# A change to a kernel

A Trainium2 kernel in raw Bass. Each change is traced through the code before it is run; then its result is given, and at the end why.

## The inputs

The reference program's inputs, by name, type and shape:

~~~text
x: float32 [6250, 256]
src: int32 [206250]
dst: int32 [206250]
L0_gnn_W0: float32 [256, 256]
L0_gnn_b0: float32 [256]
L0_gnn_g0: float32 [256]
L0_gnn_bt0: float32 [256]
L0_gnn_W1: float32 [256, 256]
L0_gnn_b1: float32 [256]
L0_gnn_g1: float32 [256]
L0_gnn_bt1: float32 [256]
L0_ffn_gate_w: float32 [256, 16]
L0_ffn_gate_b: float32 [16]
L0_ffn_w1: float32 [16, 256, 512]
L0_ffn_b1: float32 [16, 512]
L0_ffn_w2: float32 [16, 512, 256]
L0_ffn_b2: float32 [16, 256]
L0_ffn_gamma: float32 [256]
L0_ffn_beta: float32 [256]
~~~

## The kernel

This version passes the check below. Parts that the changes do not touch are left out, as marked.

~~~python
from contextlib import ExitStack, contextmanager
import numpy as np
import concourse.bass as bass
from concourse import mybir
F32 = mybir.dt.float32
F32R = mybir.dt.float32r
BF16 = mybir.dt.bfloat16
FP16 = mybir.dt.float16
I32 = mybir.dt.int32
U32 = mybir.dt.uint32
U8 = mybir.dt.uint8
ALU = mybir.AluOpType
ACT = mybir.ActivationFunctionType
AX = mybir.AxisListType
P = 128
N = 6250
D = 256
NT = -(-N // P)
NPAD = NT * P
LAST = N - (NT - 1) * P
E = 206250
ROWS = -(-E // (P * P))
# ... lines 23 to 25 left out
BD = 2
SLOTS = P
REAL = SLOTS - BD
WIN = 8
BW = WIN // BD
WSLOTS = 3 * P
WT = 7
NBLK = WT * P * BW
KEYS = NT * BD
# ... lines 35 to 38 left out
NE = 16
FF = 512
# ... lines 41 to 44 left out
class Chain:
    def __init__(self, engine, sem):
        self.engine, self.sem, self.n = engine, sem, 0
    def __call__(self, ins):
        self.later(ins)
        self.engine.wait_ge(self.sem, self.n)
    def later(self, ins):
        self.n += 1
        ins.then_inc(self.sem, 1)
def edge_stage(nc, m, src, dst):
    with ExitStack() as ctx:
        def sb(name, shape, dt):
            return ctx.enter_context(nc.sbuf_tensor(name, shape, dt))
        def ps(name, shape):
            return ctx.enter_context(nc.psum_tensor(name, shape, F32))
# ... lines 60 to 67 stand in the diff
        row_i = sb("row_i", [P, WT, P], I32)
        cnt = sb("cnt", [P, WT], F32)
        win_start, win_start_i = sb("win_start", [P, WT], F32), sb("win_start_i", [P, WT], I32)
        win_i = sb("win_i", [P, WT, WSLOTS], I32)
        sub = sb("sub", [P, WT, BW], F32)
        start_i = sb("start_i", [P, WT, BW], I32)
# ... lines 74 to 100 stand in the diff
                sp.dma_start(m.codes.rearrange("(p c) -> p c", p=P), dst_i[:]).then_inc(s_codes, 16)
                sp.wait_ge(s_deg, 1)
                sp.dma_start(m.deg.rearrange("(w p d) -> p w d", p=P, d=WIN), deg[:]).then_inc(s_degd, 16)
# ... lines 104 to 113 stand in the diff
                    act.activation(lo[:, w % 2, :, :], lo_i[:, w, :, :], ACT.Copy).then_inc(s_lo, 1)
                    if w >= 1:
                        act.wait_ge(s_lo_t, w)
                        act.activation(block_columns(m.loT, w - 1), lt[(w - 1) % 2][:].rearrange("p (j b) -> p j b", j=BW), ACT.Copy).then_inc(s_ev2, 1)
                act.wait_ge(s_lo_t, WT)
                act.activation(block_columns(m.loT, WT - 1), lt[(WT - 1) % 2][:].rearrange("p (j b) -> p j b", j=BW), ACT.Copy).then_inc(s_ev2, 1)
# ... lines 120 to 130 stand in the diff
                for w in range(WT):
                    pool.iota(code[:, w, :, REAL:SLOTS], pattern=[[loop * BD, BW], [loop, BD]], base=loop * P * WIN * w,
                              channel_multiplier=loop * WIN).then_inc(s_const, 1)
                rows = m.codes.rearrange("(r c) -> r c", c=P)
                edges = m.codes.rearrange("(e o) -> e o", o=1)
                pool.wait_ge(s_codes, 16)
                pool.wait_ge(s_row, 1)
# ... lines 138 to 144 left out
                for w in range(WT):
                    pool.wait_ge(s_start, w + 1)
                    for j in range(BW):
                        pool.indirect_dma_start(out=code[:, w, j, 0:REAL], out_offset=None, in_=edges,
                                                in_offset=bass.IndirectOffsetOnAxis(ap=start_i[:, w, j:j + 1], axis=0)).then_inc(s_slots[w], 16)
            @block.vector
# ... lines 151 to 170 stand in the diff
                step(dve.tensor_scalar(row_i[:], row_i[:], CODE, None, ALU.arith_shift_right))
                for w in range(WT):
                    step(dve.tensor_scalar(below[:, 0:P], row_i[:, w, :], first[:, w, 0:1], 0.0, ALU.is_lt, ALU.add,
                                           accum_out=cnt[:, w:w + 1]))
                step(dve.scalar_tensor_tensor(out=win_start[:], in0=rowf[:], scalar=float(P), in1=cnt[:], op0=ALU.mult, op1=ALU.add))
                dve.tensor_copy(win_start_i[:], win_start[:]).then_inc(s_win, 1)
                step(dve.memset(sub[:], 0.0))
                for w in range(WT):
# ... lines 179 to 186 stand in the diff
                    dve.wait_ge(s_key_t, w + 1)
                    dve.tensor_scalar(block_columns(m.keyT, w), pt[w % 2][:].rearrange("p (j b) -> p j b", j=BW), 500.0, None,
                                      ALU.min).then_inc(s_ev, 1)
                for w in range(WT):
                    q = w % 2
                    dve.wait_ge(s_slots[w], 16 * BW)
# ... lines 193 to 209 stand in the diff
                step(dve.reduce_sum(sums[:, 0:1], deg[:].rearrange("p w d -> p (w d)"), AX.X))
                step(dve.tensor_scalar(over[:], deg[:].rearrange("p w d -> p (w d)"), 255.0, 0.0, ALU.is_gt, ALU.add,
                                       accum_out=sums[:, 1:2]))
# ... lines 213 to 230 stand in the diff
                    if w >= 2:
                        pe.wait_ge(s_ev2, w - 1)
                    for j in range(BW):
                        last = pe.transpose(lt[w % 2][:, j * P:(j + 1) * P], lo[:, w % 2, j, :], m.ident[:])
                    last.then_inc(s_lo_t, 1)
                    pe.wait_ge(s_keys, w + 1)
                    if w >= 2:
                        pe.wait_ge(s_ev, w - 1)
                    for j in range(BW):
# ... lines 240 to 246 stand in the diff
    def __init__(self, nc):
        self.nc, self.live = nc, []
    def __call__(self, name):
# ... lines 250 to 255 left out
def wait(engine, sem, value):
    if not isinstance(value, int) or value > 0:
        engine.wait_ge(sem, value)
def for_tiles(engine, body, total, unroll, first=None):
    first = unroll if first is None else first
# ... lines 261 to 269 left out
def dis_stage(nc, m):
    with ExitStack() as ctx:
        deg = ctx.enter_context(nc.sbuf_tensor("deg_rows", [NT, P], F32))
        root = ctx.enter_context(nc.sbuf_tensor("deg_root", [NT, P], F32))
        pt = ctx.enter_context(nc.psum_tensor("dis_ps", [P, NT], F32))
# ... lines 275 to 278 left out
            def _(sp):
                sp.dma_start(deg[:], m.deg[0:NPAD].rearrange("(t p) -> t p", p=P)).then_inc(s_in, 16)
            @block.scalar
            def _(act):
                act.wait_ge(s_in, 16)
                act.activation(root[:], deg[:], ACT.Sqrt).then_inc(s_root, 1)
            @block.vector
            def _(dve):
                dve.wait_ge(s_root, 1)
                dve.reciprocal(deg[:], root[:]).then_inc(s_inv, 1)
                dve.wait_ge(s_t, 1)
                dve.tensor_copy(m.dis[:], pt[:]).then_inc(s_done, 1)
            @block.tensor
            def _(pe):
                pe.wait_ge(s_inv, 1)
                pe.transpose(pt[:], deg[:], m.ident[0:NT, 0:NT]).then_inc(s_t, 1)
def project_pe(pe, t, r, m, s, w):
    pe.wait_ge(s.lhs, t + 1)
    wait(pe, s.hf, t - 1)
    for k in range(2):
        last = pe.matmul(s.hp_ps[r % 2][:, 0:D], s.lhs_t[r % 2][:, k, :], w[:, k, :], start=(k == 0), stop=(k == 1))
# ... lines 300 to 311 left out
def project_buffers(ctx, nc, m, tag):
    def sem(name):
        return m.sem(f"{name}{tag}")
    s = Names()
    s.lhs_t = [ctx.enter_context(nc.sbuf_tensor(f"lhs{tag}{i}", [P, 2, P], F32)) for i in range(2)]
# ... lines 317 to 325 left out
    RING = 4
    with ExitStack() as ctx:
        sem = m.sem
        def sb(name, shape, n):
            return [ctx.enter_context(nc.sbuf_tensor(f"{name}{i}", shape, F32)) for i in range(n)]
# ... lines 331 to 336 left out
        s_w, s_st, s_mv, s_root, s_rstd, s_xn, s_tr, s_zero, s_seen = (sem(n) for n in (
            "w0_in", "ln0_stats_ready", "ln0_mv_ready", "ln0_root_ready", "ln0_rstd_ready", "xn_ready", "xt_ready", "x_tail_zeroed", "ln0_stats_seen"))
# ... lines 339 to 422 left out
    def sem(name):
        return m.sem(f"{name}{tag}")
# ... lines 425 to 430 left out
    s.bias = bias
# ... lines 432 to 452 left out
        last = pe.transpose(s.zt_ps[r][:, c * P:(c + 1) * P], s.z_t[r][:, c * P:(c + 1) * P], m.ident[:])
# ... lines 454 to 467 left out
    at = t * size if isinstance(t, int) else engine.snap(engine.to_reg(t * size), min_val=0, max_val=store.shape[0] - size)
# ... lines 469 to 471 left out
    return value if isinstance(value, int) else engine.snap(engine.to_reg(value), min_val=0, max_val=1 << 20)
def tail_store(sp, t, r, m, s):
    at = tile_at(sp, m.zT, t, D, F32)
# ... lines 475 to 480 left out
    RING = 2
# ... lines 482 to 485 left out
        sem = m.sem
# ... lines 487 to 603 left out
            def _(pool):
                pool.memset(zero[:], 0.0).then_inc(s_zero, 1)
                pool.wait_ge(s_zero, 1)
                for g in range(MT // ROUND):
                    pool.dma_start(m.rows[g * ROUND * P:(g + 1) * ROUND * P, :].rearrange("(p n) d -> p n d", p=P),
                                   zero[:].unsqueeze(1).to_broadcast([P, ROUND, D])).then_inc(s_zeroed, 16)
                pool.wait_ge(s_zeroed, 16 * (MT // ROUND))
# ... lines 611 to 616 left out
    RING = 4
    with ExitStack() as ctx:
        def sb(name, shape, dt):
            return ctx.enter_context(nc.sbuf_tensor(name, shape, dt))
# ... lines 621 to 630 left out
            def _(sp):
                with when(sp, m, BAD):
                    sp.dma_start(code[:], m.codes.rearrange("(p c) -> p c", p=P)).then_inc(s_in, 16)
# ... lines 634 to 650 left out
            def _(pe):
                with when(pe, m, BAD):
                    def count(t, r, u):
                        pe.wait_ge(s_one, t + 1)
                        pe.matmul(total[:], lo1[r][:], hi1[r][:], start=isinstance(t, int) and t == 0,
                                  stop=isinstance(t, int) and t == CH - 1).then_inc(s_used, 1)
                    for_slots(pe, count, CH, RING)
            @block.scalar
            def _(act):
                with when(act, m, BAD):
                    act.wait_ge(s_used, CH)
                    act.activation(root[:], total[:], ACT.Sqrt, bias=m.ones[:, 0:1]).then_inc(s_root, 1)
def any_sums(nc, m, tag, bias):
    RING = 4
    with ExitStack() as ctx:
        def sb(name, shape, n, dt=F32):
            return [ctx.enter_context(nc.sbuf_tensor(f"{name}{tag}{i}", shape, dt)) for i in range(n)]
        def sem(name):
            return m.sem(f"{name}{tag}")
# ... lines 670 to 673 left out
        diag, equal = sb("any_diag", [P, P], 2), sb("any_equal", [P, P], 2)
        h_rows, sums, new = sb("any_h_rows", [P, D], RING), sb("any_sums", [P, D], RING), sb("any_new", [P, D], RING)
# ... lines 676 to 678 left out
        s_edges, s_split, s_row, s_now, s_diag, s_dst, s_equal, s_part, s_new, s_seen, s_seen2 = (sem(n) for n in (
            "any_edges_in", "any_edges_split", "any_row_ready", "any_now_ready", "any_diag_ready", "any_dst_rows_ready", "any_equal_ready",
            "any_part_ready", "any_new_ready", "any_rows_may_load", "any_sums_may_load"))
        s_stored = [sem(f"any_row_stored{i}_") for i in range(2)]
        s_h, s_old, s_sent = ([sem(f"{n}{i}_") for i in range(RING)] for n in ("any_h_rows_in", "any_sums_in", "any_sums_stored"))
# ... lines 684 to 761 left out
            def _(act):
                with when(act, m, BAD):
                    for_slots(act, lambda t, r, u: tail_relu(act, t, r, u, m, s), NT, 2)
# ... lines 765 to 790 left out
        s_mv, s_root, s_dve = (m.sem(n + tag) for n in ("bn_mv_ready", "bn_root_ready", "bn_step"))
# ... lines 792 to 804 left out
            def _(act):
                act.wait_ge(s_mv, 1)
                act.activation(root[:], mv[:, :, 1], ACT.Sqrt, bias=m.eps[:, 0:1]).then_inc(s_root, 1)
def load_zt(sp, t, r, u, m, zt, s_in, s_free, free):
    at = tile_at(sp, m.zT, t, D, F32)
# ... lines 810 to 812 left out
    RING = 4
# ... lines 814 to 818 left out
        s_w, s_half = m.sem("w1_in"), m.sem("lhs_half_ready")
        with nc.Block() as block:
            @block.sync
            def _(sp):
                sp.dma_start(w[:], w_dram.rearrange("(k p) n -> p k n", p=P)).then_inc(s_w, 16)
                for_slots(sp, lambda t, r, u: load_zt(sp, t, r, u, m, zt, s_in, s.h, t - RING + 1), NT, RING)
# ... lines 825 to 836 left out
            def _(pe):
                pe.wait_ge(s_w, 16)
                def tile(t, r, u):
                    pe.wait_ge(s_half, t + 1)
                    project_pe(pe, t, r, m, s, w)
                for_slots(pe, tile, NT, RING)
# ... lines 843 to 871 left out
        sem = m.sem
# ... lines 873 to 902 left out
                    def step(t, r, u, prod, tail):
                        if not isinstance(t, int) or t + 2 < NT:
                            load(t + 2, r)
                        if tail:
                            tail_store(sp, t - 1, 1 - r, m, s)
# ... lines 908 to 914 left out
                    def step(t, r, u, prod, tail):
                        if tail:
                            tail_add(dve, t - 1, 1 - r, m, s)
                        if not isinstance(t, int) or t + 1 < NT:
                            widen(dve, t + 1, 1 - r, u + r, 0, SPLIT, s_v)
                        if tail:
                            tail_stats(dve, t - 1, 1 - r, m, s, LAST if isinstance(t, int) and t - 1 == NT - 1 else P)
# ... lines 922 to 926 left out
                    def step(t, r, u, prod, tail):
                        if tail:
                            tail_low(act, t - 1, 1 - r, m, s)
                        if not isinstance(t, int) or t + 1 < NT:
                            widen(act, t + 1, 1 - r, u + r, SPLIT, NT, s_a)
                        if tail:
                            tail_relu(act, t - 1, 1 - r, u + (r - 1), m, s)
# ... lines 934 to 953 left out
def gate_stage(nc, m, x, gate_w, gate_b, beta, ew1):
    RING = 4
    with ExitStack() as ctx:
        sem = m.sem
        def sb(name, shape, dt=F32):
            return ctx.enter_context(nc.sbuf_tensor(name, shape, dt))
# ... lines 960 to 981 left out
        (s_w, s_zero, s_zn, s_zb, s_x1, s_st, s_seen, s_mv, s_root, s_rstd, s_xn, s_xt, s_xc, s_g, s_lg) = (sem(n) for n in (
            "gate_w_in", "x_gate_tail_zeroed", "zn_ready", "z_back", "x1_ready", "ln1_stats_ready", "ln1_stats_seen", "ln1_mv_ready",
            "ln1_root_ready", "ln1_rstd_ready", "xn1_ready", "xn1_transposed", "xn1_t_copied", "gate_ready", "logit_ready"))
# ... lines 985 to 994 left out
        with nc.Block() as block:
# ... lines 996 to 1009 left out
                def step(t, r, u):
                    if has(t, -3):
                        load(t + 3, (r + 3) % 4, u)
                    if has(t, 2):
                        at = tile_at(sp, m.x1b, t - 2, D, F32)
                        sp.wait_ge(s_x1b, t - 1)
                        sp.dma_start(at, x1b[r % 2][:]).then_inc(s_x1o[r % 2], 16)
# ... lines 1017 to 1024 left out
                def step(t, r, u):
                    if has(t, 1):
                        q = (r + 1) % 2
                        pool.wait_ge(s_x1, t)
                        wait(pool, s_x1o[q], 16 * (2 * u + (r - 1) // 2))
                        pool.sem_inc(s_seen2, 1)
                        pool.tensor_tensor(x1b[q][:], x1[(r + 3) % RING][:], bet[:], ALU.add).then_inc(s_x1b, 1)
# ... lines 1032 to 1059 left out
            def _(pe):
# ... lines 1061 to 1068 left out
                def step(t, r, u):
# ... lines 1070 to 1077 left out
                    if has(t, 4):
# ... lines 1079 to 1081 left out
                        for c in range(2):
                            last = pe.matmul(gps[q][:, 0:NE], xnT[q][:, c, :], gw[:, c, :], start=(c == 0), stop=(c == 1))
# ... lines 1084 to 1118 left out
def at_tile(t, lag):
    return slice(t + lag, t + lag + 1) if isinstance(t, int) else bass.ds(t + lag, 1)
def route_stage(nc, m):
    TE = NT * NE
    HALF = TE // 2
    with ExitStack() as ctx:
        sem = m.sem
        def sb(name, shape, dt=F32):
            return ctx.enter_context(nc.sbuf_tensor(name, shape, dt))
        rank_i, rank = sb("rank_i", [P, NE], I32), sb("rank", [P, NE])
        tile_i, tile_f = sb("tile_i", [1, MT], I32), sb("tile_f", [1, MT])
        below, all_ones = sb("below_diag", [P, P], BF16), sb("all_ones", [P, P], BF16)
# ... lines 1131 to 1138 left out
        end = [sb(f"end{i}", [P, NE]) for i in range(2)]
# ... lines 1140 to 1144 left out
        tot = ctx.enter_context(nc.psum_tensor("total_ps", [P, 2, 512], F32))
        s_pool, s_ready, s_dve, s_oh, s_mm, s_diff, s_e = (sem(n) for n in (
            "route_pool_step", "route_constants", "route_step", "one_hots_ready", "ranks_ready", "gap_ready", "exp_ready"))
        with nc.Block() as block:
            @block.gpsimd
            def _(pool):
                step = Chain(pool, s_pool)
                pool.iota(rank_i[:], pattern=[[-1, NE]], base=NE, channel_multiplier=0).then_inc(s_ready, 1)
                pool.iota(tile_i[:], pattern=[[1, MT]], base=0, channel_multiplier=0).then_inc(s_ready, 1)
                step(pool.memset(below[:], 1.0))
                pool.memset(all_ones[:], 1.0).then_inc(s_ready, 1)
                pool.affine_select(out=below[:], in_=below[:], compare_op=ALU.is_gt, fill=0.0, base=0,
                                   pattern=[[1, P]], channel_multiplier=-1).then_inc(s_ready, 1)
# ... lines 1158 to 1163 stand in the diff
                wide = [P, NT, NE]
                dve.wait_ge(s_ready, 5)
                step(dve.tensor_copy(rank[:], rank_i[:]))
                step(dve.tensor_copy(tile_f[:], tile_i[:]))
# ... lines 1168 to 1222 left out
            def _(act):
                act.wait_ge(s_diff, 1)
                act.activation(m.weight[1][:], m.weight[1][:], ACT.Exp).then_inc(s_e, 1)
            @block.tensor
            def _(pe):
                pe.wait_ge(s_oh, 1)
                for c in range(2):
                    part = both[:].rearrange("p t e -> p (t e)")[:, c * HALF:(c + 1) * HALF]
                    pe.matmul(pre[:, c, 0:HALF], below[:], part, start=True, stop=True)
                    last = pe.matmul(tot[:, c, 0:HALF], all_ones[:], part, start=True, stop=True)
                last.then_inc(s_mm, 1)
def scatter_stage(nc, m, eb1, ew2, eb2):
    RING = 4
    with ExitStack() as ctx:
# ... lines 1237 to 1263 stand in the diff
                    wait(act, s_sent[r], 32 * u)
                    act.activation(xn[r][:].unsqueeze(1), m.xn[:, at_tile(t, 0), :], ACT.Copy).then_inc(s_in, 1)
                for k in range(4):
                    act.dma_start(m.ew2[:, k, :, :], ew2[:, k * P:(k + 1) * P, :].rearrange("e p f -> p e f")).then_inc(s_w, 16)
                for_slots(act, copy, NT, RING)
                act.wait_ge(m.s_weights, 32)
# ... lines 1270 to 1295 stand in the diff
                    pool.wait_ge(s_at, 2 * (t + 1))
                    pool.sem_inc(s_seen, 1)
                    for k in range(2):
                        pool.indirect_dma_start(out=m.rows, out_offset=bass.IndirectOffsetOnAxis(ap=at[k][r][0:n, :], axis=0),
                                                in_=xn[r][0:n, :], in_offset=None).then_inc(s_sent[r], 16)
                for_slots(pool, send, NT, RING)
                for r in range(RING):
                    pool.wait_ge(s_sent[r], 32 * ((NT + RING - 1 - r) // RING))
def expert_stage(nc, m):
    RING = 2
    with ExitStack() as ctx:
        sem = m.sem
        def sb(name, shape, n, dt=F32):
            return [ctx.enter_context(nc.sbuf_tensor(f"{name}{i}", shape, dt)) for i in range(n)]
        def ps(name):
            return [ctx.enter_context(nc.psum_tensor(f"{name}{i}", [P, 512], F32)) for i in range(2)]
# ... lines 1312 to 1319 stand in the diff
            rounds = (MT - 8) // 4
            with engine.Fori(0, rounds) as i:
                for k in range(4):
# ... lines 1323 to 1327 left out
        with nc.Block() as block:
            @block.sync
            def _(sp):
                rows, ys = m.rows.rearrange("n d -> (n d)").bitcast(U8), m.ys.rearrange("n d -> (n d)").bitcast(U8)
                def load(t, r):
                    at = tile_at(sp, rows, t, D, F32)
# ... lines 1334 to 1337 left out
                def step(t, r, u):
                    if has(t, -2):
                        load(t + 2, (r + 2) % 4)
                    if has(t, 3):
                        q = (r + 1) % 4
                        at = tile_at(sp, ys, t - 3, D, F32)
                        sp.wait_ge(s_yc, t - 2)
                        sp.dma_start(at, ye[q][:]).then_inc(s_out[q], 16)
# ... lines 1346 to 1349 left out
            def _(pe):
                def step(t, r, u):
                    if has(t, 0):
                        pe.wait_ge(s_in[r], 16 * (u + 1))
                        wait(pe, s_xc, t - 1)
                        for c in range(2):
# ... lines 1356 to 1362 stand in the diff
                        last.then_inc(s_ht, 1)
                    if has(t, 1):
# ... lines 1365 to 1375 stand in the diff
                        e = pe.value_load(m.expert[0:1, at_tile(t, -3)], min_val=0, max_val=NE - 1)
                        pe.wait_ge(s_hc, t - 2)
                        wait(pe, s_yc, t - 4)
                        pe.matmul(yps[q][:, 0:D], m.pick[:, bass.ds(e, 1), :].rearrange("k o n -> k (o n)"), m.eb2[:], start=True, stop=False)
                        for k in range(4):
                            last = pe.matmul(yps[q][:, 0:D], hT[q][:, k, :], m.ew2[:, k, bass.ds(e, 1), :].rearrange("p o f -> p (o f)"),
# ... lines 1382 to 1385 left out
            def _(act):
                def step(t, r, u):
                    if has(t, 0):
                        act.wait_ge(s_xt, t + 1)
                        wait(act, s_h, t - 1)
                        act.activation(xT[r % 2][:].rearrange("p c n -> p (c n)"), xps[r % 2][:, 0:D], ACT.Copy).then_inc(s_xc, 1)
                    if has(t, 1):
# ... lines 1393 to 1407 stand in the diff
                        wait(dve, s_out[q], 16 * (u if r == 3 else u - 1))
                        dve.tensor_copy(ye[q][:], yps[q % 2][:, 0:D]).then_inc(s_yc, 1)
                steps(dve, step)
def combine_stage(nc, m, gamma, out):
    RING = 4
    with ExitStack() as ctx:
        sem = m.sem
        def sb(name, shape, n, dt=F32):
            return [ctx.enter_context(nc.sbuf_tensor(f"{name}{i}", shape, dt)) for i in range(n)]
        gam = ctx.enter_context(nc.sbuf_tensor("gamma_sb", [P, D], F32))
        y1, y2, x1, res = (sb(n, [P, D], RING) for n in ("y1_", "y2_", "x1_beta_c", "res"))
        at = [sb(f"from{k}_", [P, 1], RING, I32) for k in range(2)]
# ... lines 1420 to 1423 left out
        s_at, s_seen, s_part, s_y, s_st, s_seen2, s_mv, s_root, s_rstd, s_scaled, s_res = (sem(n) for n in (
# ... lines 1425 to 1435 left out
        with nc.Block() as block:
# ... lines 1437 to 1463 left out
                def step(t, r, u):
                    if has(t, 0):
                        pool.wait_ge(s_at, 2 * (t + 1))
                        wait(pool, s_y, t - RING + 1)
                        pool.sem_inc(s_seen, 1)
                        for k, y in enumerate((y1, y2)):
                            pool.indirect_dma_start(out=y[r][:], out_offset=None, in_=m.ys,
                                                    in_offset=bass.IndirectOffsetOnAxis(ap=at[k][r][:], axis=0)).then_inc(s_got[r], 16)
# ... lines 1472 to 1513 left out
            def _(act):
                def index(t, r, u):
                    wait(act, s_got[r], 32 * u)
                    for k in range(2):
                        act.activation(at[k][r][:], m.slot[k][:, at_tile(t, 0)], ACT.Copy).then_inc(s_at, 1)
# ... lines 1519 to 1529 left out
def program(nc, x, src, dst, w0, b0, g0, bt0, w1, b1, g1, bt1, gate_w, gate_b, ew1, eb1, ew2, eb2, gamma, beta, out):
    def dram(name, shape, dt):
        return nc.dram_tensor(name, shape, dt).ap()
    m = Names()
    m.codes = dram("edge_codes", [EPAD], I32)
    m.deg = dram("degrees", [NBLK * BD], F32)
    m.counts = dram("counts", [NT * P * NT * P], U8)
    m.zT = dram("z_t", [NT * P * D * 4], U8)
    m.x1b = dram("x1_beta_dram", [NT * P * D * 4], U8)
    m.any_h = dram("any_h_dram", [(NT + 1) * P * D * 4], U8)
# ... lines 1540 to 1546 stand in the diff
    with ExitStack() as ctx:
        def sb(name, shape, dt):
            return ctx.enter_context(nc.sbuf_tensor(name, shape, dt))
        m.iota16, m.iota4 = sb("iota16", [P, P], FP16), sb("iota4", [P, P, 4], FP16)
        m.ident, m.ones = sb("ident", [P, P], F32), sb("ones", [P, P], F32)
        m.flags = sb("flags", [P, 2], I32)
# ... lines 1553 to 1556 left out
        m.scale, m.offset = sb("bn_scale", [P, 2], F32), sb("bn_offset", [P, 2], F32)
        with nc.sbuf_tensor("keyT", [P, NBLK], FP16) as m.keyT, nc.sbuf_tensor("loT", [P, NBLK], FP16) as m.loT:
# ... lines 1559 to 1562 left out
            with nc.sbuf_tensor("h", [P, NT, 2, D], F32R) as m.h:
# ... lines 1564 to 1575 left out
        m.slot = [sb(f"slot{k}", [P, NT], I32) for k in range(2)]
        m.expert = sb("tile_expert", [1, MT], I32)
        m.xn = sb("xn_kept", [P, NT, D], F32)
        with ExitStack() as big:
# ... lines 1580 to 1591 stand in the diff
        combine_stage(nc, m, gamma, out)
def parameter_stage(nc, m, columns):
    s_in, s_eps = m.sem("parameters_in"), m.sem("eps_set")
    with nc.Block() as block:
        @block.sync
        def _(sp):
            with nc.allow_non_contiguous_dma(reason="six vectors of 256 words"):
                for t, v in columns:
                    sp.dma_start(t[:], v.rearrange("(c p) -> p c", p=P)).then_inc(s_in, 16)
            sp.wait_ge(s_in, 16 * len(columns))
        @block.vector
        def _(dve):
            dve.memset(m.eps[:], EPS).then_inc(s_eps, 1)
# ... lines 1605 to 1618 left out
~~~

## The check

Each version is built for the chip and then run in the instruction-level simulator with its race detector on. The run must end, and the outputs must be finite and agree with the reference within bounds. A version can fail by a data race, a semaphore race, a deadlock, NaN or inf, wrong values, a read of memory that it has not written, or a refusal by the build. The simulator fills memory that was never written with NaN and refuses most reads of bytes that still belong to an earlier tile.

## Change 1, to the kernel above

~~~diff
--- before.py
+++ after.py
@@ -60,8 +60,10 @@
         sem = m.sem
         iota_i = sb("iota_i", [P, P], I32)
         src_i, dst_i = sb("src_i", [P, CH], I32), sb("dst_i", [P, CH], I32)
-        head_i, head = sb("head_i", [P, ROWS], I32), sb("head", [P, ROWS], F32)
-        head_diag = sb("head_diag", [P, ROWS, P], F32)
+        head_i, head = sb("head_i", [P, ROWS], I32), sb("head", [P, ROWS], FP16)
+        ident16, ones16 = sb("ident16", [P, P], FP16), sb("ones16", [P, P], FP16)
+        head_diag, heads = sb("head_diag", [P, ROWS, P], FP16), sb("heads", [P, ROWS * P], FP16)
+        window_i, window = sb("window_i", [P, WT], I32), sb("window", [P, WT], F32)
         first_i, first = sb("first_i", [P, WT, BW], I32), sb("first", [P, WT, WIN // BD], F32)
         below = sb("below", [P, ROWS * P], BF16)
         rowf, rowi = sb("rowf", [P, WT], F32), sb("rowi", [P, WT], I32)
@@ -74,27 +76,29 @@
         code = sb("code", [P, WT, BW, SLOTS], I32)
         slot_dst, hi, lo_i = (sb(n, [P, WT, BW, SLOTS], I32) for n in ("slot_dst", "hi", "lo_i"))
         dl, no_dst, key, lo = (sb(n, [P, 2, BW, SLOTS], F32) for n in ("dl", "no_dst", "key", "lo"))
-        hit = sb("hit", [P, SLOTS], BF16)
+        hit = sb("hit", [P, 2, WIN, SLOTS], BF16)
+        minus = sb("minus_128", [P, 1], F32)
         deg = sb("deg", [P, WT, WIN], F32)
         over = sb("over", [P, WT * WIN], BF16)
         sums, bad = sb("sums", [P, 2], F32), sb("bad", [P, 1], F32)
         head_ps = ps("head_ps", [P, 4, 512])
         pt = [ps(f"keys_ps{i}", [P, 512]) for i in range(2)]
         lt = [ps(f"los_ps{i}", [P, 512]) for i in range(2)]
-        (s_pads, s_src_in, s_dst_in, s_code, s_codes, s_const, s_pool, s_dve, s_diag, s_heads, s_row, s_rows, s_win, s_start, s_lo_i, s_lo,
+        (s_pads, s_pads_src, s_src_in, s_dst_in, s_code, s_codes, s_const, s_pool, s_dve, s_diag, s_heads, s_row, s_rows, s_win, s_start, s_lo_i, s_lo,
          s_keys, s_key_t, s_lo_t, s_ev, s_ev2, s_deg, s_degd, s_sums, s_total) = (sem(n) for n in (
-             "pads_set", "src_in", "dst_in", "codes_packed", "codes_stored", "constants_ready", "pool_step", "dve_step",
+             "dst_pads_set", "src_pads_set", "src_in", "dst_in", "codes_packed", "codes_stored", "constants_ready", "pool_step", "dve_step",
              "head_diagonals_ready", "heads_ready", "row_index_ready", "rows_in", "window_starts_ready", "block_starts_ready",
              "los_ready", "los_widened", "keys_ready", "keys_transposed", "los_transposed", "keys_copied", "los_copied",
              "degrees_ready", "degrees_stored", "sums_ready", "total_ready"))
+        s_heads_copied, s_dl, s_no_dst = sem("heads_copied"), sem("dl_ready"), sem("no_dst_ready")
         s_window = [sem(f"window_in{w}") for w in range(WT)]
         s_slots = [sem(f"slots_in{w}") for w in range(WT)]
         full = E // CH
-        heads = head_ps[:].rearrange("p a b -> p (a b)")[:, 0:ROWS * P]
+        head_sums = head_ps[:].rearrange("p a b -> p (a b)")[:, 0:ROWS * P]
         with nc.Block() as block:
             @block.sync
             def _(sp):
-                sp.wait_ge(s_pads, 2)
+                sp.wait_ge(s_pads, 1)
                 sp.dma_start(dst_i[0:full, :], dst[0:full * CH].rearrange("(p c) -> p c", p=full)).then_inc(s_dst_in, 16)
                 sp.dma_start(dst_i[full:full + 1, 0:E - full * CH], dst[full * CH:E].rearrange("(a c) -> a c", a=1)).then_inc(s_dst_in, 16)
                 sp.wait_ge(s_code, 1)
@@ -104,10 +108,16 @@
                 sp.wait_ge(s_degd, 16)
             @block.scalar
             def _(act):
-                act.wait_ge(s_pads, 2)
+                act.wait_ge(s_pads_src, 1)
                 act.dma_start(src_i[0:full, :], src[0:full * CH].rearrange("(p c) -> p c", p=full)).then_inc(s_src_in, 16)
                 act.dma_start(src_i[full:full + 1, 0:E - full * CH], src[full * CH:E].rearrange("(a c) -> a c", a=1)).then_inc(s_src_in, 16)
+                act.wait_ge(s_heads, 1)
+                act.activation(heads[:], head_sums, ACT.Copy).then_inc(s_heads_copied, 1)
                 for w in range(WT):
+                    act.wait_ge(s_dl, w + 1)
+                    if w >= 2:
+                        act.wait_ge(s_keys, w - 1)
+                    act.activation(no_dst[:, w % 2, :, :], dl[:, w % 2, :, :], ACT.Relu, scale=128.0, bias=minus[:, 0:1]).then_inc(s_no_dst, 1)
                     act.wait_ge(s_lo_i, w + 1)
                     if w >= 2:
                         act.wait_ge(s_lo_t, w - 1)
@@ -120,11 +130,14 @@
             @block.gpsimd
             def _(pool):
                 step = Chain(pool, s_pool)
+                pool.memset(src_i[96:P, :], 0).then_inc(s_pads_src, 1)
+                pool.wait_ge(s_pads_src, 1)
                 step(pool.memset(m.ident[:], 0.0))
                 pool.affine_select(out=m.ident[:], in_=m.ident[:], compare_op=ALU.not_equal, fill=1.0, base=0,
                                    pattern=[[-1, P]], channel_multiplier=1).then_inc(s_const, 1)
                 pool.memset(m.ones[:], 1.0).then_inc(s_const, 1)
                 pool.iota(first_i[:], pattern=[[P * WIN, WT], [BD, BW]], base=0, channel_multiplier=WIN).then_inc(s_const, 1)
+                pool.iota(window_i[:], pattern=[[P, WT]], base=0, channel_multiplier=1).then_inc(s_const, 1)
                 step(pool.iota(iota_i[:], pattern=[[1, P]], base=0, channel_multiplier=0))
                 pool.tensor_copy(m.iota16[:], iota_i[:]).then_inc(s_const, 1)
                 loop = (1 << CODE) + 1
@@ -151,20 +164,24 @@
             def _(dve):
                 step = Chain(dve, s_dve)
                 dve.memset(dst_i[96:P, :], NO_NODE).then_inc(s_pads, 1)
-                dve.memset(src_i[96:P, :], 0).then_inc(s_pads, 1)
-                dve.wait_ge(s_const, 4 + WT)
+                step.later(dve.memset(minus[:], -128.0))
+                dve.wait_ge(s_const, 5 + WT)
                 step.later(dve.tensor_copy(first[:], first_i[:]))
                 step.later(dve.tensor_copy(m.iota4[:], m.iota16[:].unsqueeze(2).to_broadcast([P, P, 4])))
+                step.later(dve.tensor_copy(window[:], window_i[:]))
+                step.later(dve.tensor_copy(ident16[:], m.ident[:]))
+                step(dve.tensor_copy(ones16[:], m.ones[:]))
                 dve.wait_ge(s_dst_in, 32)
-                step(dve.tensor_copy(head[:], dst_i[:].rearrange("p (r c) -> p r c", c=P)[:, :, 0]))
-                dve.tensor_tensor(head_diag[:], m.ident[:].unsqueeze(1).to_broadcast([P, ROWS, P]),
+                step(dve.tensor_scalar(head_i[:], dst_i[:].rearrange("p (r c) -> p r c", c=P)[:, :, 0], 3, None, ALU.arith_shift_right))
+                step(dve.tensor_copy(head[:], head_i[:]))
+                dve.tensor_tensor(head_diag[:], ident16[:].unsqueeze(1).to_broadcast([P, ROWS, P]),
                                   head[:].unsqueeze(2).to_broadcast([P, ROWS, P]), ALU.mult).then_inc(s_diag, 1)
                 dve.wait_ge(s_src_in, 32)
                 dve.scalar_tensor_tensor(out=dst_i[:], in0=dst_i[:], scalar=CODE, in1=src_i[:], op0=ALU.logical_shift_left,
                                          op1=ALU.bitwise_or).then_inc(s_code, 1)
-                dve.wait_ge(s_heads, 1)
+                dve.wait_ge(s_heads_copied, 1)
                 for w in range(WT):
-                    step(dve.tensor_scalar(below[:], heads, first[:, w, 0:1], 0.0, ALU.is_lt, ALU.add, accum_out=rowf[:, w:w + 1]))
+                    step(dve.tensor_scalar(below[:], heads[:], window[:, w:w + 1], 0.0, ALU.is_lt, ALU.add, accum_out=rowf[:, w:w + 1]))
                 step(dve.tensor_scalar(rowf[:], rowf[:], -1.0, 0.0, ALU.add, ALU.max))
                 dve.tensor_copy(rowi[:], rowf[:]).then_inc(s_row, 1)
                 dve.wait_ge(s_rows, 16 * WT)
@@ -179,8 +196,9 @@
                     dve.wait_ge(s_window[w], 16)
                     step(dve.tensor_scalar(win_i[:, w, :], win_i[:, w, :], CODE, None, ALU.arith_shift_right))
                     for j in range(1, BW):
-                        step(dve.tensor_scalar(below[:, 0:WSLOTS], win_i[:, w, :], first[:, w, j:j + 1], 0.0, ALU.is_lt, ALU.add,
+                        step.later(dve.tensor_scalar(below[:, j * WSLOTS:(j + 1) * WSLOTS], win_i[:, w, :], first[:, w, j:j + 1], 0.0, ALU.is_lt, ALU.add,
                                                accum_out=sub[:, w, j:j + 1]))
+                    dve.wait_ge(s_dve, step.n)
                     step(dve.tensor_scalar(sub[:, w, :], sub[:, w, :], win_start[:, w:w + 1], None, ALU.add))
                     dve.tensor_copy(start_i[:, w, :], sub[:, w, :]).then_inc(s_start, 1)
                 def copy_keys(w):
@@ -193,17 +211,21 @@
                     dve.tensor_scalar(lo_i[:, w, :, :], code[:, w, :, :], P - 1, None, ALU.bitwise_and).then_inc(s_lo_i, 1)
                     step.later(dve.tensor_scalar(hi[:, w, :, :], code[:, w, :, :], 7, (1 << CODE - 7) - 1, ALU.arith_shift_right, ALU.bitwise_and))
                     step(dve.tensor_scalar(slot_dst[:, w, :, :], code[:, w, :, :], CODE, None, ALU.arith_shift_right))
-                    step(dve.tensor_tensor(dl[:, q, :, :], slot_dst[:, w, :, :], first[:, w, :].unsqueeze(2).to_broadcast([P, BW, SLOTS]), ALU.subtract))
-                    step.later(dve.tensor_scalar(no_dst[:, q, :, :], dl[:, q, :, :], 1.0, 128.0, ALU.is_gt, ALU.mult))
+                    if w >= 2:
+                        dve.wait_ge(s_no_dst, w - 1)
+                    dve.tensor_tensor(dl[:, q, :, :], slot_dst[:, w, :, :], first[:, w, :].unsqueeze(2).to_broadcast([P, BW, SLOTS]),
+                                      ALU.subtract).then_inc(s_dl, 1)
+                    dve.wait_ge(s_dl, w + 1)
                     if w >= 2:
                         dve.wait_ge(s_key_t, w - 1)
                     step(dve.scalar_tensor_tensor(out=key[:, q, :, :], in0=hi[:, w, :, :], scalar=float(BD), in1=dl[:, q, :, :],
                                                   op0=ALU.mult, op1=ALU.add))
-                    dve.tensor_tensor(key[:, q, :, :], key[:, q, :, :], no_dst[:, q, :, :], ALU.add).then_inc(s_keys, 1)
                     for j in range(BW):
                         for d in range(BD):
-                            step(dve.tensor_scalar(hit[:], dl[:, q, j, :], float(d), 0.0, ALU.is_equal, ALU.add,
-                                                   accum_out=deg[:, w, j * BD + d:j * BD + d + 1]))
+                            step.later(dve.tensor_scalar(hit[:, q, j * BD + d, :], dl[:, q, j, :], float(d), 0.0, ALU.is_equal, ALU.add,
+                                                         accum_out=deg[:, w, j * BD + d:j * BD + d + 1]))
+                    dve.wait_ge(s_no_dst, w + 1)
+                    dve.tensor_tensor(key[:, q, :, :], key[:, q, :, :], no_dst[:, q, :, :], ALU.add).then_inc(s_keys, 1)
                     if w >= 1:
                         copy_keys(w - 1)
                 dve.sem_inc(s_deg, 1)
@@ -213,18 +235,18 @@
                 dve.sem_inc(s_sums, 1)
                 copy_keys(WT - 1)
                 dve.wait_ge(s_total, 1)
-                step(dve.tensor_scalar(bad[:], heads[:, 0:1], float(E + NBLK * BD), None, ALU.not_equal))
-                step(dve.tensor_tensor(bad[:], bad[:], heads[:, 1:2], ALU.add))
+                step(dve.tensor_scalar(bad[:], head_sums[:, 0:1], float(E + NBLK * BD), None, ALU.not_equal))
+                step(dve.tensor_tensor(bad[:], bad[:], head_sums[:, 1:2], ALU.add))
                 step(dve.tensor_scalar(m.flags[:, BAD:BAD + 1], bad[:], 0.0, None, ALU.is_gt))
                 step(dve.tensor_scalar(m.flags[:, GOOD:GOOD + 1], bad[:], 0.0, None, ALU.is_equal))
             @block.tensor
             def _(pe):
-                pe.wait_ge(s_const, 4 + WT)
+                pe.wait_ge(s_const, 5 + WT)
                 pe.wait_ge(s_diag, 1)
                 diag = head_diag[:].rearrange("p r c -> p (r c)")
                 for a in range(0, ROWS * P, 512):
                     end = min(a + 512, ROWS * P)
-                    last = pe.matmul(heads[:, a:end], m.ones[:], diag[:, a:end], start=True, stop=True)
+                    last = pe.matmul(head_sums[:, a:end], ones16[:], diag[:, a:end], start=True, stop=True)
                 last.then_inc(s_heads, 1)
                 for w in range(WT):
                     pe.wait_ge(s_lo, w + 1)
@@ -240,7 +262,7 @@
                         last = pe.transpose(pt[w % 2][:, j * P:(j + 1) * P], key[:, w % 2, j, :], m.ident[:])
                     last.then_inc(s_key_t, 1)
                 pe.wait_ge(s_sums, 1)
-                pe.matmul(heads[:, 0:2], m.ones[:], sums[:], start=True, stop=True).then_inc(s_total, 1)
+                pe.matmul(head_sums[:, 0:2], m.ones[:], sums[:], start=True, stop=True).then_inc(s_total, 1)
 def block_columns(t, w):
     return t[:, w * P * BW:(w + 1) * P * BW].rearrange("p (b j) -> p j b", j=BW)
 class Semaphores:
@@ -1158,6 +1180,10 @@
                 step(pool.memset(valid[:], 1.0))
                 pool.affine_select(out=valid[:, NT - 1:NT], in_=valid[:, NT - 1:NT], compare_op=ALU.is_gt, fill=0.0, base=LAST,
                                    pattern=[[0, 1]], channel_multiplier=-1).then_inc(s_ready, 1)
+                step(pool.memset(m.pick[:], 0.0))
+                for k in range(3):
+                    step(pool.affine_select(out=m.pick[:], in_=m.pick[:], compare_op=ALU.not_equal, fill=1.0, base=-NE * k,
+                                            pattern=[[-1, NE], [0, P]], channel_multiplier=1))
             @block.vector
             def _(dve):
                 step = Chain(dve, s_dve)
@@ -1237,27 +1263,32 @@
         sem = m.sem
         xn = [ctx.enter_context(nc.sbuf_tensor(f"xn_s{i}", [P, D], F32)) for i in range(RING)]
         at = [[ctx.enter_context(nc.sbuf_tensor(f"at{k}_{i}", [P, 1], I32)) for i in range(RING)] for k in range(2)]
-        brow = ctx.enter_context(nc.sbuf_tensor("bias_rows", [P, 96], F32))
-        bres = ctx.enter_context(nc.sbuf_tensor("bias_rest", [P, 96], F32))
-        bpart = ctx.enter_context(nc.sbuf_tensor("bias_parts", [P, 3, 96], BF16))
-        s_w, s_b, s_pick, s_dve, s_parts, s_pst, s_pin = (sem(n) for n in (
-            "expert_weights2_in", "expert_bias_in", "pick_step", "bias_step", "bias_parts_ready", "bias_parts_stored", "bias_parts_in"))
+        rows1 = ctx.enter_context(nc.sbuf_tensor("bias1_rows", [NE * FF // P, P], F32))
+        brow = ctx.enter_context(nc.sbuf_tensor("bias2_rows", [P, NE * D // P], F32))
+        bres = ctx.enter_context(nc.sbuf_tensor("bias2_rest", [P, NE * D // P], F32))
+        bpart = ctx.enter_context(nc.sbuf_tensor("bias2_parts", [P, 3, NE * D // P], BF16))
+        columns = ctx.enter_context(nc.psum_tensor("bias1_ps", [P, NE * FF // P], F32))
+        s_w, s_b, s_b1, s_col, s_b1t, s_dve, s_parts, s_pst, s_pin = (sem(n) for n in (
+            "expert_weights2_in", "bias2_in", "bias1_in", "bias1_columns_ready", "bias1_copied", "bias_step", "bias_parts_ready",
+            "bias_parts_stored", "bias_parts_in"))
         s_in = sem("rows_copied")
         s_seen = sem("send_may_start")
         s_at, s_sent = sem("at_ready"), [sem(f"rows_sent{i}") for i in range(RING)]
         with nc.Block() as block:
             @block.sync
             def _(sp):
-                sp.dma_start(brow[:, 0:64], eb1.rearrange("e f -> (e f)").rearrange("(p n) -> p n", p=P)).then_inc(s_b, 16)
-                sp.dma_start(brow[:, 64:96], eb2.rearrange("e f -> (e f)").rearrange("(p n) -> p n", p=P)).then_inc(s_b, 16)
+                sp.dma_start(rows1[:], eb1.rearrange("e (c p) -> (e c) p", p=P)).then_inc(s_b1, 16)
+                sp.dma_start(brow[:], eb2.rearrange("e f -> (e f)").rearrange("(p n) -> p n", p=P)).then_inc(s_b, 16)
                 sp.wait_ge(s_parts, 1)
                 for k in range(3):
-                    sp.dma_start(m.b1_parts[k, :].rearrange("(p n) -> p n", p=P), bpart[:, k, 0:64]).then_inc(s_pst, 16)
-                    sp.dma_start(m.b2_parts[k, :].rearrange("(p n) -> p n", p=P), bpart[:, k, 64:96]).then_inc(s_pst, 16)
-                sp.wait_ge(s_pst, 96)
-                sp.dma_start(m.eb1[:], m.b1_parts.rearrange("k (e f) -> (k e) f", e=NE)).then_inc(s_pin, 16)
+                    sp.dma_start(m.b2_parts[k, :].rearrange("(p n) -> p n", p=P), bpart[:, k, :]).then_inc(s_pst, 16)
+                sp.wait_ge(s_pst, 48)
                 sp.dma_start(m.eb2[:], m.b2_parts.rearrange("k (e f) -> (k e) f", e=NE)).then_inc(s_pin, 16)
-                sp.wait_ge(s_pin, 32)
+                sp.wait_ge(s_pin, 16)
+            @block.tensor
+            def _(pe):
+                pe.wait_ge(s_b1, 16)
+                pe.transpose(columns[:], rows1[:], m.ident[0:NE * FF // P, 0:NE * FF // P]).then_inc(s_col, 1)
             @block.scalar
             def _(act):
                 def copy(t, r, u):
@@ -1270,26 +1301,23 @@
                 act.wait_ge(s_w, 64)
             @block.vector
             def _(dve):
+                def index(t, r, u):
+                    wait(dve, s_sent[r], 32 * u)
+                    for k in range(2):
+                        dve.tensor_copy(at[k][r][:], m.slot[k][:, at_tile(t, 0)]).then_inc(s_at, 1)
+                for_slots(dve, index, NT, RING)
                 step = Chain(dve, s_dve)
-                dve.wait_ge(s_b, 32)
+                dve.wait_ge(s_col, 1)
+                dve.tensor_copy(m.b1t[:], columns[:]).then_inc(s_b1t, 1)
+                dve.wait_ge(s_b, 16)
                 step(dve.tensor_copy(bpart[:, 0, :], brow[:]))
                 step(dve.tensor_tensor(bres[:], brow[:], bpart[:, 0, :], ALU.subtract))
                 step(dve.tensor_copy(bpart[:, 1, :], bres[:]))
                 step(dve.tensor_tensor(brow[:], bres[:], bpart[:, 1, :], ALU.subtract))
                 step(dve.tensor_copy(bpart[:, 2, :], brow[:]))
                 dve.sem_inc(s_parts, 1)
-                def index(t, r, u):
-                    wait(dve, s_sent[r], 32 * u)
-                    for k in range(2):
-                        dve.tensor_copy(at[k][r][:], m.slot[k][:, at_tile(t, 0)]).then_inc(s_at, 1)
-                for_slots(dve, index, NT, RING)
             @block.gpsimd
             def _(pool):
-                step = Chain(pool, s_pick)
-                step(pool.memset(m.pick[:], 0.0))
-                for k in range(3):
-                    step(pool.affine_select(out=m.pick[:], in_=m.pick[:], compare_op=ALU.not_equal, fill=1.0, base=-NE * k,
-                                            pattern=[[-1, NE], [0, P]], channel_multiplier=1))
                 def send(t, r, u):
                     n = LAST if isinstance(t, int) and t == NT - 1 else P
                     pool.wait_ge(s_in, t + 1)
@@ -1312,8 +1340,8 @@
         xe, xT, hid, hT, ye = sb("xe", [P, D], 4), sb("xeT", [P, 2, P], 2), sb("hid", [P, FF], 2), sb("hidT", [P, 4, P], 2), sb("ye", [P, D], 4)
         xps, hps, tps, yps = ps("xe_ps"), ps("hid_ps"), ps("hidT_ps"), ps("ye_ps")
         s_in, s_out = [sem(f"xe_in{i}") for i in range(4)], [sem(f"ye_stored{i}") for i in range(4)]
-        s_xt, s_xc, s_h, s_relu, s_ht, s_hc, s_y, s_yc = (sem(n) for n in (
-            "xe_transposed", "xeT_copied", "hid_ready", "hid_relu", "hid_transposed", "hidT_copied", "ye_ready", "ye_copied"))
+        s_xt, s_xc, s_h, s_hid, s_ht, s_hc, s_y, s_yc = (sem(n) for n in (
+            "xe_transposed", "xeT_copied", "hid_ready", "hid_copied", "hid_transposed", "hidT_copied", "ye_ready", "ye_copied"))
         def steps(engine, body):
             for t in range(8):
                 body(t, t % 4, t // 4)
@@ -1356,7 +1384,7 @@
                             last = pe.transpose(xps[r % 2][:, c * P:(c + 1) * P], xe[r][:, c * P:(c + 1) * P], m.ident[:])
                         last.then_inc(s_xt, 1)
                     if has(t, 2):
-                        pe.wait_ge(s_relu, t - 1)
+                        pe.wait_ge(s_hid, t - 1)
                         wait(pe, s_hc, t - 3)
                         for c in range(4):
                             last = pe.transpose(tps[r % 2][:, c * P:(c + 1) * P], hid[r % 2][:, c * P:(c + 1) * P], m.ident[:])
@@ -1365,11 +1393,10 @@
                         q = (r + 1) % 2
                         e = pe.value_load(m.expert[0:1, at_tile(t, -1)], min_val=0, max_val=NE - 1)
                         pe.wait_ge(s_xc, t)
-                        wait(pe, s_relu, t - 2)
-                        pe.matmul(hps[q][:], m.pick[:, bass.ds(e, 1), :].rearrange("k o n -> k (o n)"), m.eb1[:], start=True, stop=False)
+                        wait(pe, s_hid, t - 2)
                         for k in range(2):
                             last = pe.matmul(hps[q][:], xT[q][:, k, :], m.ew1[:, k, bass.ds(e, 1), :].rearrange("p o f -> p (o f)"),
-                                             start=False, stop=(k == 1))
+                                             start=(k == 0), stop=(k == 1))
                         last.then_inc(s_h, 1)
                     if has(t, 3):
                         q = (r + 1) % 2
@@ -1393,15 +1420,19 @@
                         q = (r + 1) % 2
                         act.wait_ge(s_h, t)
                         wait(act, s_ht, t - 2)
-                        act.activation(hid[q][:], hps[q][:], ACT.Relu).then_inc(s_relu, 1)
+                        act.activation(hid[q][:], hps[q][:], ACT.Copy).then_inc(s_hid, 1)
                 steps(act, step)
             @block.vector
             def _(dve):
                 def step(t, r, u):
                     if has(t, 2):
+                        e = dve.value_load(m.expert[0:1, at_tile(t, -2)], min_val=0, max_val=NE - 1)
                         dve.wait_ge(s_ht, t - 1)
                         wait(dve, s_y, t - 3)
-                        dve.tensor_copy(hT[r % 2][:].rearrange("p c n -> p (c n)"), tps[r % 2][:]).then_inc(s_hc, 1)
+                        for c in range(4):
+                            last = dve.tensor_scalar(hT[r % 2][:, c, :], tps[r % 2][:, c * P:(c + 1) * P], m.b1t[:, bass.ds(e * 4 + c, 1)], 0.0,
+                                                     ALU.add, ALU.max)
+                        last.then_inc(s_hc, 1)
                     if has(t, 3):
                         q = (r + 1) % 4
                         dve.wait_ge(s_y, t - 2)
@@ -1540,7 +1571,6 @@
     m.any_sum = dram("any_sum_dram", [(NT + 1) * P * D * 4], U8)
     m.rows = dram("expert_rows", [MT * P, D], F32)
     m.ys = dram("expert_out", [MT * P, D], F32)
-    m.b1_parts = dram("b1_parts", [3, NE * FF], BF16)
     m.b2_parts = dram("b2_parts", [3, NE * D], BF16)
     m.sem = Semaphores(nc)
     m.s_weights = nc.alloc_semaphore("expert_weights_in")
@@ -1580,12 +1610,12 @@
             def big_sb(name, shape, dt):
                 return big.enter_context(nc.sbuf_tensor(name, shape, dt))
             m.ew1 = big_sb("ew1", [P, 2, NE, FF], F32)
+            m.pick = big_sb("pick", [3 * NE, NE, P], BF16)
             with nc.sbuf_tensor("logits", [P, NT, NE], F32) as m.logits:
                 gate_stage(nc, m, x, gate_w, gate_b, beta, ew1)
                 route_stage(nc, m)
             m.ew2 = big_sb("ew2", [P, 4, NE, D], F32)
-            m.eb1, m.eb2 = big_sb("eb1", [3 * NE, FF], BF16), big_sb("eb2", [3 * NE, D], BF16)
-            m.pick = big_sb("pick", [3 * NE, NE, P], BF16)
+            m.b1t, m.eb2 = big_sb("b1_columns", [P, NE * FF // P], F32), big_sb("eb2", [3 * NE, D], BF16)
             m.sem.renew()
             scatter_stage(nc, m, eb1, ew2, eb2)
             expert_stage(nc, m)
~~~

### Trace

1. Hunks in order.
- Declarations: `head` becomes FP16. New are `ident16`, `ones16`, `heads` (SBUF, FP16), `window_i`, `window`, `minus`, `s_pads_src`, `s_heads_copied`, `s_dl`, `s_no_dst`. `hit` grows to [P, 2, WIN, SLOTS], and the PSUM view is renamed `head_sums`.
- SP and ACT waits: pads are split over two semaphores. ACT copies the heads and computes `no_dst`.
- Pool: memset of `src_i` rows, plus a `window_i` iota. `s_const` total is 5 + WT.
- DVE: heads are shifted by 3 and compared with the window number; `below` is cut into three parts with `step.later`; in the slot loop the hits become `step.later`, and the key add moves behind them.
- PE: `head_sums`, `ones16`, the new count.
- Route: `m.pick` is built there.
- Scatter: the first bias is transposed into `m.b1t`; the index loop comes first on DVE.
- Expert: the bias matmul for layer 1 goes, ReLU and bias move to DVE.
- Program: `m.pick` is allocated earlier, `m.eb1` and `b1_parts` go.

2. Pads. `dve.memset(dst_i[96:P, :], NO_NODE)` gives `s_pads` = 1 and SP waits 1. Pool's memset of `src_i` gives `s_pads_src` = 1 and ACT waits 1. CH is 13*128 = 1664 (as `ROWS` and the views imply), full = 123, so rows 96 to 127 are set before the DMAs overwrite part of them. Each queue now waits for the buffer that it writes.

3. Constants. Pool increments `s_const` for ident, ones, first_i, window_i, iota16 and seven code iotas: 12 = 5 + 7. DVE and PE both wait 12. `ident16` and `ones16` are finished at `step(dve.tensor_copy(ones16...))`, which waits the running count, and `s_diag` comes later, so PE's read of `ones16` is ordered.

4. Heads arithmetic. `first[:, w, 0]` is 8*(128w+p); head < 8W is equivalent to head>>3 < W for integers. Node values give at most 6249>>3 = 781, exact in FP16. `NO_NODE` is not printed, but shifted left by CODE it must still fit a 32-bit word, and 1/8 of it stays finite. The sum over the diagonal has one nonzero term. ACT reads 1664 columns after `s_heads`, and DVE waits `s_heads_copied`. The later matmul into `head_sums[:, 0:2]` follows `s_sums`, hence follows that read.

5. Window starts. The slices of `below` for j = 1, 2, 3 are 384:768, 768:1152, 1152:1536, inside 1664. The accumulators are separate columns of `sub`. `dve.wait_ge(s_dve, step.n)` stands before `sub` is read. This use of `step.later` is closed by its own wait.

6. Does the new `no_dst` value work? relu(128*dl - 128) is 0 for dl = 0 or 1, 128 for dl = 2 and more above. The key then lies at 128 or higher and is clamped to 500, so it matches no key column. `minus` was written under a count that DVE has awaited before the first `s_dl`.

7. Ring checks, w = 2: DVE waits `s_no_dst` >= 1 before rewriting `dl[q=0]`, so ACT's read at w = 0 is done. DVE's own hit reads of w = 0 were counted in `s_dve`, and `step(slot_dst)` of w = 1 waits for them. ACT waits `s_keys` >= 1 before rewriting `no_dst[0]`. `key[0]` waits `s_key_t` >= 1. These hold for the middle trips.

8. Could this cycle deadlock? DVE at w waits `s_no_dst` = w+1. ACT reaches that after finishing trip w-1, which needs `s_lo_t` >= w-1, thus PE's lo transposes of trip w-2, which need no keys later than those of trip w-3. `s_dl` = w+1 and `s_lo_i` come before DVE's wait. `copy_keys(w-1)` needs PE trip w-1, whose keys and los are already issued. No cycle.

9. Who awaits the hits of the last trip? At w = 6 the eight instructions are
`step.later(dve.tensor_scalar(hit[:, q, j * BD + d, :], ... accum_out=deg[:, w, ...]))`.
`later` increments `self.n` and attaches an increment, but emits no wait. Earlier trips are covered by the next trip's `step(slot_dst)`. For w = 6 there is no next trip. What follows is `dve.wait_ge(s_no_dst, 7)`, which ACT satisfies from `s_dl` = 7, raised before the hits. Then comes the key add, which increments `s_keys`. Then `copy_keys(5)` waits `s_key_t` >= 6, satisfied by PE after `s_keys` = 6, from trip 5. Neither wait implies that trip 6's hits have completed.

10. Next line: `dve.sem_inc(s_deg, 1)`. The hunk shows it directly after the loop, with no line left out. It is a standalone increment, not attached to a hit. The Trainium skill's page "PSUM — Partial Sum Buffer" says that a sequencer-only increment waits just for dispatch of earlier instructions and is no completion signal. In the old code each hit was a full `step`, so the eighth was awaited before this line. That wait is removed and not replaced.

11. Consumer. SP runs `sp.wait_ge(s_deg, 1)` and then a DMA that reads all of `deg[:]`. It can read `deg[:, 6, :]` while the accumulator writes are pending. Nothing orders the two accesses: the `s_dve` increments of these hits are first waited on by the step around `reduce_sum`, after `s_deg` has been raised.

12. The same engine has a second exposure. `step(dve.reduce_sum(sums[:, 0:1], deg[:]...))` reads `deg` before any `s_dve` wait for trip 6. The skill's page "VectorE: DVE Perf Modes" warns that the drain does not make a same-engine read-after-write safe. It also records that one intervening op removes the observed staleness; here the key add and the `copy_keys(5)` op intervene. That softens the value risk on silicon, but gives no semaphore order. The DMA pair in step 11 does not depend on this point.

13. Scatter. `rows1` row e*4+c, column p becomes `m.b1t[p, e*4+c]` = eb1[e, 128c+p]. The transpose writes 64 fp32 columns, one bank. DVE waits `s_col`. SP counts: three stores give 48, one load gives 16. Indices no longer wait behind the bias work.

14. Expert. DVE reads `m.b1t[:, e*4+c]` with the expert of tile t-2, and feature 128c+p sits on partition p of `hT[:, c, :]`, so the bias lands right. `start=(k == 0)` replaces the bias matmul's start. Only the last of four DVE writes increments `s_hc`; PE's wait relies on the in-order Vector queue for the first three, a lesser suspicion left open. `m.pick` has its writers chained on Pool in route, a block before its reader.

15. Weighing. The arithmetic and the rings hold. The unordered pair is `deg[:, 6, :]`, written by the last trip's hits and read by SP's DMA (and by `reduce_sum`). It lies in the first large stage and is independent of data, so a detector based on semaphore order should report it before any value is compared. Wrong degrees are the weaker alternative. The forecast is a data race.

Verdict before the run: it fails with a data race (chance of passing: 13 in 100).

### Result

The version read memory that it had not written, or went out of bounds.

~~~text
RuntimeError: Attempt to read data for sbuf tensor deg (id: 57) accessed memory that's partially uninitialized
~~~

## Trying a fix

Steps 9 to 11 found this fault: the message's `deg`, "partially uninitialized", is the tensor whose last column block still lacks awaited hits when `s_deg` rises. A wait for `step.n` ahead of that increment covers both readers, the DMA and `reduce_sum`.

~~~diff
--- before.py
+++ after.py
@@ -229,4 +229,5 @@
                     if w >= 1:
                         copy_keys(w - 1)
+                dve.wait_ge(s_dve, step.n)
                 dve.sem_inc(s_deg, 1)
                 step(dve.reduce_sum(sums[:, 0:1], deg[:].rearrange("p w d -> p (w d)"), AX.X))
~~~

After the loop `step.n` counts every hit, so the new wait returns only once all columns of `deg` are written; all those increments are already issued, so it adds no deadlock and no count changes. The batched hits stay. The remaining risk is a later fault that this one hid, mainly in the expert stage, where only the last of four Vector writes to `hT` raises `s_hc`. In-order Vector execution makes that likely to hold. Chance of passing: 83 in 100.

The patched version passed the check.

The run confirms that waiting for the eight hits of trip 6 before `dve.sem_inc(s_deg, 1)` satisfies the check; it was not run on a chip, and it does not show which reader stopped the first run. The patch cures the fault with no more order than the readers need: the batched hits stay, and only a start of the DMA or of `reduce_sum` before those hits have completed is given up. The check needed no other printed place mended.

## Why change 1 failed

The deciding rule comes from the code and the check: a counted increment orders nothing until some wait covers the count, and an unawaited first write may be missing at the read. Before the change each hit was a full `step`, whose wait also covered the last trip.

A chip is exposed too: the Trainium skill's "PSUM — Partial Sum Buffer" page says that a sequencer-only increment is no completion signal. DMA could then store stale degrees (not run).

The trace in hindsight. Steps 9 to 12 reach the real place and both possible readers. Step 15 went wrong: "a detector based on semaphore order should report it before any value is compared". It weighed a race against wrong values only, and did not ask what `deg[:, 6, :]` held before the hits. The printed code gives `deg = sb("deg", [P, WT, WIN], F32)` no memset, and its only printed writer is the hits' `accum_out`, so 8 of its 56 columns could still be unwritten. The check says that never-written memory is NaN and that such a read fails, which made a read of unwritten memory a serious candidate. Which checker speaks first is not stated in the printed text.

Step 14 left open that only the last of four writes to `hT` increments `s_hc`. The patched version keeps those lines and passed, which settles it for the check only.

To carry over. When per-instruction waits become counted increments with a later wait, check that some wait covers the last loop trip before its results are read or another engine is told that they are ready. A standalone `sem_inc` is not such a wait. If the unawaited write is the first to those bytes, weigh an unwritten read beside a race.
